# A change to a kernel

A Trainium2 kernel in raw Bass. Each change is traced through the code before it is run; then its result is given, and at the end why.

## The inputs

From the reference program:

~~~python
kernel_name = 'mk_gnn_resnorm_d4_gnn_r32_54dcc8'
~~~

The reference program's inputs, by name, type and shape:

~~~text
x: float32 [3125, 128]
src: int32 [100000]
dst: int32 [100000]
edge_type_8: int32 [100000]
L0_gnn_W1: float32 [128, 128]
L0_gnn_b1: float32 [128]
L0_gnn_W2: float32 [128, 128]
L0_gnn_b2: float32 [128]
L1_gnn_weight: float32 [8, 128, 128]
L1_gnn_self_weight: float32 [128, 128]
L1_gnn_bias: float32 [128]
L2_gnn_W_self: float32 [128, 128]
L2_gnn_b_self: float32 [128]
L2_gnn_W_neigh: float32 [128, 128]
L2_gnn_b_neigh: float32 [128]
L2_gnn_W_gate: float32 [128, 256]
L2_gnn_b_gate: float32 [128]
L2_gnn_ln_gamma: float32 [128]
L2_gnn_ln_beta: float32 [128]
L3_gnn_W1: float32 [128, 512]
L3_gnn_a_src1: float32 [8, 64]
L3_gnn_a_dst1: float32 [8, 64]
L3_gnn_b1: float32 [512]
L3_gnn_W2: float32 [512, 512]
L3_gnn_a_src2: float32 [8, 64]
L3_gnn_a_dst2: float32 [8, 64]
L3_gnn_b2: float32 [512]
L3_gnn_W3: float32 [512, 128]
L3_gnn_a_src3: float32 [1, 128]
L3_gnn_a_dst3: float32 [1, 128]
L3_gnn_b3: float32 [128]
~~~

## The kernel

This version passes the check below. Parts that the changes do not touch are left out, as marked.

~~~python
from contextlib import ExitStack
import concourse.bass as bass
from concourse import mybir
F32 = mybir.dt.float32
I32 = mybir.dt.int32
F16 = mybir.dt.float16
ALU = mybir.AluOpType
ACT = mybir.ActivationFunctionType
AX = mybir.AxisListType.X
P = 128
N = 3125
E = 100000
D = 128
R = 8
HEADS, HID = 8, 64
HC = HEADS * HID
HALF = (HC + HEADS) // 2
N_LOOP = 625
WINDOWS = -(-N // P)
W = WINDOWS + WINDOWS % 2
NP = W * P
B = 4
GROUP = B * P
GROUPS = -(-E // GROUP)
V = GROUPS + WINDOWS - 1
UNROLL = 4
AHEAD = 3
TILES = -(-E // P)
T_PAD = -(-TILES // UNROLL) * UNROLL
DEG_LO = 25
DEG_HI = N // DEG_LO
CW = 16
CW_BLOCK = P // CW
C_WINDOWS = WINDOWS * CW_BLOCK
CB = 2
C_GROUPS = -(-E // (CB * P))
CV = -(-(C_GROUPS + C_WINDOWS - 1) // UNROLL) * UNROLL
C_COLS = WINDOWS * CW
RING = 8
STORE_LAG = 4
LOOP_W = -(-N_LOOP // P)
ROW = HC + 2 * HEADS
LN_EPS = 1e-5
SLOPE = 0.2
TINY = 1e-37
N_CONST = 13
assert V % UNROLL == 0 and W % 2 == 0 and DEG_HI * DEG_LO == N and CW_BLOCK == RING
PHASES = [("blocks", "plain"), ("dense", "gcn1"), ("blocks", "plain"), ("dense", "gcn2"),
          ("dense", "rel"), ("dense", "self"), ("pass", "norm"), ("blocks", "plain"), ("dense", "mix"), ("dense", "gate"),
          ("dense", "h1"), ("pass", "att8"), ("dense", "h2"), ("pass", "att8"), ("dense", "h3"), ("blocks", "att1")]
L0_SUM1, L0_SUM2, L2_SUM = (k for k, x in enumerate(PHASES) if x == ("blocks", "plain"))
N_WEIGHTS = 9 + 2 + 2 + 3 + 6 + 2 + 3
DENSE = {"gcn1": (1, D, 0), "gcn2": (1, D, 0), "rel": (1, R * D, R * D), "self": (1, D, 0), "mix": (2, D, 0),
# ... lines 54 to 68 left out
def before(phase, name):
    return sum(gained(*PHASES[k]).get(name, 0) for k in range(phase))
def gnn_kernel(nc, a, out):
    ctx = ExitStack()
    with ctx:
        def sb(name, shape, dt=F32):
            return ctx.enter_context(nc.sbuf_tensor(name, shape, dt))
        def ps(name, shape):
            return ctx.enter_context(nc.psum_tensor(name, shape, F32))
        sems = {}
        def sem(name):
            if name not in sems:
                sems[name] = ctx.enter_context(nc.semaphore(name))
            return sems[name]
        c_matrix = nc.dram_tensor("c_matrix", [WINDOWS, P, CW_BLOCK, C_COLS], F32).ap()
        degree_rows = nc.dram_tensor("degree_rows", [NP * R], F32).ap()
        rel_table = nc.dram_tensor("rel_table", [NP, R * D], F32).ap()
        att_table = [nc.dram_tensor(f"att_table{k}", [NP, ROW], F32).ap() for k in range(2)]
        target_rows = nc.dram_tensor("target_rows", [2, NP], F32).ap()
# ... lines 88 to 92 left out
        iota_visit = sb("iota_visit", [P, CV])
        iota_row = sb("iota_row", [P, C_WINDOWS])
        iota_node = sb("iota_node", [P, DEG_LO])
        iota_deg = sb("iota_deg", [P, DEG_LO * R], F16)
        iota_16 = sb("iota_16", [P, P], F16)
        iota_c = sb("iota_c", [P, C_COLS], F16)
        window_of = sb("window_of", [P, V + UNROLL], I32)
        c_window = sb("c_window", [P, CV], I32)
        c_slot = sb("c_slot", [P, CV], I32)
        c_keep = sb("c_keep", [P, CV])
        c_end = sb("c_end", [P, C_WINDOWS], I32)
        edge_row = sb("edge_row", [P, V + AHEAD, B], I32)
        edge_rel_row = sb("edge_rel_row", [P, V + AHEAD, B], I32)
# ... lines 106 to 114 left out
        ab = sb("ab", [P, W, 2 * HEADS])
        rel_degree = sb("rel_degree", [P, DEG_LO * R])
        node_degree = sb("node_degree", [P, DEG_LO])
        uf = sb("uf", [P, W, 2 * HEADS])
        tv = sb("tv", [P, W, 2 * HEADS])
# ... lines 120 to 133 left out
        rows_g = sb("rows_g", [P, 2, B, ROW])
        rows_w = sb("rows_w", [P, 2, B, HC + HEADS])
        onehot = sb("onehot", [P, UNROLL, B, P])
        onehot_t = sb("onehot_t", [P, 2, B, P])
        index_now = sb("index_now", [P, UNROLL, B], I32)
        factor = sb("factor", [P, B, 2 * HEADS])
        coef = sb("coef", [P, B])
# ... lines 141 to 146 left out
        CH, CCH = -(-GROUPS // P), -(-C_GROUPS // P)
        taken = [0]
        def scratch(cols, dt=F32):
            part = flat[:, taken[0]:taken[0] + cols]
            taken[0] += cols
            assert taken[0] <= W * (HC + HEADS)
            return part if dt is F32 else part.bitcast(dt)
# ... lines 154 to 157 left out
        select = scratch(CH * V).rearrange("p (c v) -> p c v", c=CH)
        c_select = scratch(CCH * CV).rearrange("p (c v) -> p c v", c=CCH)
        free_order = scratch(2 * T_PAD, I32).rearrange("p (k t) -> p k t", k=2)
        deg_hi, deg_lo, deg_tmp = scratch(T_PAD), scratch(T_PAD), scratch(T_PAD)
        deg_int = scratch(T_PAD, I32)
        g_flat = rows_g[:, :, :, :].rearrange("p s b c -> p (s b c)")
        w_flat = rows_w[:, :, :, :].rearrange("p s b c -> p (s b c)")
        TH = 100
        below = w_flat[:, 0:TH * DEG_LO].rearrange("p (k d) -> p k d", k=TH)
        above = sb("above", [P, C_WINDOWS])
        step_row = sb("step_row", [P, C_WINDOWS])
        step_int = sb("step_int", [P, C_WINDOWS], I32)
        step_col = sb("step_col", [P, 4])
        window_f = sb("window_f", [P, CV])
        group_f = sb("group_f", [P, CV])
        reached = w_flat[:, 0:2 * CV].rearrange("p (c v) -> p c v", c=2)
        c_lo = sb("c_lo", [P, CV + 1, CB])
        c_key = sb("c_key", [P, CV + 1, CB])
        deg_hot = w_flat[:, 0:UNROLL * DEG_LO * R // 2].bitcast(F16).rearrange("p (u c) -> p u c", u=UNROLL)
        hi_hot = g_flat[:, CW_BLOCK * C_COLS:CW_BLOCK * C_COLS + UNROLL * P // 2].bitcast(F16).rearrange("p (u c) -> p u c", u=UNROLL)
        lo_hot = onehot[:, :, :, :].rearrange("p u b c -> p (u b c)")[:, 0:UNROLL * CB * P // 2].bitcast(F16) \
            .rearrange("p (u b c) -> p u b c", u=UNROLL, b=CB)
        key_hot = w_flat[:, 0:UNROLL * CB * C_COLS // 2].bitcast(F16).rearrange("p (u b c) -> p u b c", u=UNROLL, b=CB)
        c_int = tile_t[:, :, :].rearrange("p s c -> p (s c)")[:, 0:CV].bitcast(I32).rearrange("p (k v) -> p k v", k=2)
        ring = g_flat[:, 0:RING * C_COLS].rearrange("p (k c) -> p k c", k=RING)
        cat = flat[:, 0:W * 2 * D].rearrange("p (w c) -> p w c", w=W)
        z = flat[:, W * 2 * D:W * 3 * D].rearrange("p (w c) -> p w c", w=W)
        acc = flat[:, W * 3 * D:W * (4 * D + 1)].rearrange("p (w c) -> p w c", w=W)
        spare = rows_w[:, :, :, :].rearrange("p s b c -> p (s b c)")[:, 0:W * D].rearrange("p (w c) -> p w c", w=W)
        setup_rows = g_flat
        c_block = flat[:, 0:2 * CW_BLOCK * C_COLS].rearrange("p (s d h) -> p s d h", s=2, h=WINDOWS)
        slope1 = g_flat[:, 0:CW_BLOCK * C_COLS].rearrange("p (d h) -> p d h", h=WINDOWS)
        slope2 = flat[:, W * 2 * D:W * 2 * D + CW_BLOCK * C_COLS].rearrange("p (d h) -> p d h", h=WINDOWS)
        h_one = w_flat[:, 0:W * (D + 1)].rearrange("p (w c) -> p w c", w=W)
        target_now = tile_t[:, :, 0:2 * P].rearrange("p s (k d) -> p s k d", k=2)
        att_rows = {"h1": setup_rows[:, 0:2 * HC].rearrange("p (k c) -> p k c", k=2),
                    "h2": setup_rows[:, 2 * HC:4 * HC].rearrange("p (k c) -> p k c", k=2),
                    "h3": setup_rows[:, 4 * HC:4 * HC + 2 * D].rearrange("p (k c) -> p k c", k=2)}
# ... lines 196 to 198 left out
        ps_t = ps("ps_t", [P, 2, 512])
        ps_v = ps("ps_v", [P, 2, 512])
        BIAS = {}
        for k, name in enumerate(["L0_gnn_b1", "L0_gnn_b2", "L1_gnn_bias", "L2_gnn_b_self", "L2_gnn_b_neigh",
                                  "L2_gnn_b_gate", "L2_gnn_ln_gamma", "L2_gnn_ln_beta", "L3_gnn_b3"]):
            BIAS[name] = rows[:, k * D:(k + 1) * D]
        def over_windows(row):
            return row.unsqueeze(1).to_broadcast([P, W, row.shape[-1]])
        def over_features(column, n=D):
            return column.unsqueeze(2).to_broadcast([P, column.shape[1], n])
        def gather_table(phase):
            att_before = sum(1 for k in range(phase) if PHASES[k] == ("pass", "att8"))
            kind = PHASES[phase][1]
            if kind == "norm":
                return rel_table.rearrange("n (r c) -> (n r) c", c=D), edge_rel_row, D
            return att_table[att_before], edge_row, ROW
        def lookup_values(kind):
            return (rel_norm, R) if kind == "norm" else (tv, 2 * HEADS)
        def loop_tiles(eng, head, body):
            head()
            body(0, 0, 0, False)
            body(1, 1, 0, False)
            with eng.Fori(1, W // 2 - 1) as i:
                body(i * 2, 0, i, False)
                body(i * 2 + 1, 1, i, False)
            body(W - 2, 0, W // 2 - 1, False)
            body(W - 1, 1, W // 2 - 1, True)
        def loop_blocks(eng, body):
            body(0, 0, 0)
            body(1, 1, 0)
            with eng.Fori(1, WINDOWS // 2) as i:
                body(i * 2, 0, i)
                body(i * 2 + 1, 1, i)
            body(WINDOWS - 1, 0, WINDOWS // 2)
        def later(n, at):
            return not isinstance(n, int) or n >= at
        def loop_visits(eng, head, body, tail, visits=V):
            head()
            for n in range(UNROLL):
                body(n, n)
            with eng.Fori(1, visits // UNROLL) as i:
                for k in range(UNROLL):
                    body(i * UNROLL + k, k)
            tail()
        N_TARGETS = (CW, P)
        N_EDGE_LOADS = 2 * (-(-(C_GROUPS - 1) // P) + 1) + 3 * (-(-(GROUPS - 1) // P) + 1)
        WALKS = [(C_WINDOWS, CV, C_GROUPS, CB, 2), (WINDOWS, V, GROUPS, B, 3)]
        def ordered(walk, k, b, half):
            if walk == 0:
                return (ps_sum, ps_tail, ps_t, ps_v)[2 * k + b][:, half, 0:CV // 2]
            return (ps_tail, ps_sum, ps_t)[k][:, b // 2, b % 2 * 256 + half * (V // 2):b % 2 * 256 + (half + 1) * (V // 2)]
        block = ctx.enter_context(nc.Block())
        @block.sync
        def _(sp):
            sp.wait_ge(sem("lists_cleared"), 3)
            for k, name in enumerate(["dst", "edge_type_8"]):
                whole = E // P
                sp.dma_start(free_order[:, k, 0:whole], a[name][0:whole * P].rearrange("(p t) -> p t", p=P)).then_inc(sem("free_loaded"), 16)
                sp.dma_start(free_order[0:E - whole * P, k, whole:whole + 1],
                             a[name][whole * P:E].rearrange("(p t) -> p t", t=1)).then_inc(sem("free_loaded"), 16)
            for lists, names, groups, size in ((c_raw, ("src", "dst"), C_GROUPS, CB * P), (raw, ("src", "dst", "edge_type_8"), GROUPS, GROUP)):
                for k, name in enumerate(names):
                    for g in range(0, groups - 1, P):
# ... lines 262 to 272 left out
                sp.dma_start(row, a[name].partition_broadcast(P)).then_inc(sem("weights_loaded"), 16)
# ... lines 274 to 284 left out
                    sp.dma_start(att_rows[name][:, k, :], a[f"L3_gnn_a_{side}{layer}"].rearrange("h c -> (h c)").partition_broadcast(P)).then_inc(sem("weights_loaded"), 16)
            for k in range(2):
                sp.dma_start(bias_wide[:, k, :], a[f"L3_gnn_b{k + 1}"].partition_broadcast(P)).then_inc(sem("weights_loaded"), 16)
# ... lines 288 to 293 left out
            sp.wait_ge(sem("c_walk_ready"), 1)
            for w in range(RING - STORE_LAG, RING):
                sp.sem_inc(sem(f"c_stored{w}"), 16)
            with sp.Fori(0, WINDOWS) as j:
                for w in range(CW_BLOCK):
                    end = sp.value_load(c_end[0:1, bass.ds(j * CW_BLOCK + w, 1)], min_val=1, max_val=CV)
                    sp.wait_ge(sem("c_added"), end)
                    sp.dma_start(c_matrix[bass.ds(j, 1), :, w, :].rearrange("j p c -> p (j c)"), ring[:, w, :]).then_inc(sem(f"c_stored{w}"), 16)
                    sp.wait_ge(sem(f"c_stored{(w - STORE_LAG) % RING}"), j * 16 + 16)
                    sp.sem_inc(sem("c_windows_free"), 1)
            for w in range(RING - STORE_LAG, RING):
                sp.wait_ge(sem(f"c_stored{w}"), WINDOWS * 16 + 16)
                sp.sem_inc(sem("c_windows_free"), 1)
            att = 0
            for phase, (kind, what) in enumerate(PHASES):
                if kind == "blocks":
# ... lines 310 to 315 left out
                    def load_block(j, s, turn):
                        if later(j, 2):
                            sp.wait_ge(sem("block_summed"), summed + j - 1)
                        sp.dma_start(flat[:, s * CW_BLOCK * C_COLS:(s + 1) * CW_BLOCK * C_COLS],
                                     c_matrix[bass.ds(j, 1), :, :, :].rearrange("j p w c -> p (j w c)")).then_inc(sem(f"block_loaded{s}"), 16)
                        if what == "att1":
                            for k in range(2):
                                sp.dma_start(tile_t[:, s, k * P:(k + 1) * P], target_rows[k, bass.ds(j * P, P)].partition_broadcast(P)
                                             ).then_inc(sem(f"target_loaded{s}"), 16)
                    loop_blocks(sp, load_block)
                if kind == "dense" and DENSE[what][2]:
                    cols = DENSE[what][2]
                    table = {"rel": rel_table, "h1": att_table[0], "h2": att_table[1]}[what]
                    copied, stored = before(phase, "product_copied"), before(phase, "row_stored")
                    with sp.Fori(0, W // 2) as i:
                        for s in range(2):
                            sp.wait_ge(sem("product_copied"), copied + i * 2 + s + 1)
                            sp.dma_start(table[bass.ds((i * 2 + s) * P, P), 0:cols], tile_out[:, s, 0:cols]).then_inc(sem(f"row_stored{s}"), 16)
                    for s in range(2):
                        sp.wait_ge(sem(f"row_stored{s}"), stored + W // 2 * 16)
# ... lines 336 to 347 left out
        def _(pool):
# ... lines 349 to 356 left out
            pool.iota(iota_col[:, :], pattern=[[1, P]], base=0, channel_multiplier=0,
                      allow_small_or_imprecise_dtypes=True).then_inc(sem("constants"), 1)
            pool.iota(iota_part[:, :], pattern=[[0, 1]], base=0, channel_multiplier=1,
                      allow_small_or_imprecise_dtypes=True).then_inc(sem("constants"), 1)
            pool.iota(iota_rel[:, :, :], pattern=[[0, B], [1, R]], base=0, channel_multiplier=0,
                      allow_small_or_imprecise_dtypes=True).then_inc(sem("constants"), 1)
            for tile, pattern, base, across in (
                    (iota_visit[:, :], [[1, CV]], 0, 0), (iota_row[:, :], [[1, C_WINDOWS]], 0, 0), (iota_node[:, :], [[1, DEG_LO]], 0, DEG_LO),
                    (iota_deg[:, :], [[1, DEG_LO * R]], 0, 0), (iota_c[:, :], [[1, C_COLS]], 0, 0), (iota_16[:, :], [[1, P]], 0, 0)):
                pool.iota(tile, pattern=pattern, base=base, channel_multiplier=across,
                          allow_small_or_imprecise_dtypes=True).then_inc(sem("constants"), 1)
            pool.memset(zero_row[:, :], 0.0).then_inc(sem("constants"), 1)
            pool.iota(loop_mask[:, :], pattern=[[P, LOOP_W]], base=0, channel_multiplier=1,
                      allow_small_or_imprecise_dtypes=True).then_inc(sem("constants"), 1)
            pool.memset(ones[:, :], 1.0).then_inc(sem("constants"), 1)
            passes = 0
# ... lines 373 to 381 left out
                    def slope_one(j, s, turn):
                        pool.wait_ge(sem(f"target_loaded{s}"), turn * 32 + 32)
                        if later(j, 1):
                            pool.wait_ge(sem("slopes_joined"), j)
                        pool.tensor_tensor(slope1, uf[:, 0:WINDOWS, 0].unsqueeze(1).to_broadcast([P, P, WINDOWS]),
                                           target_now[:, s, 0, :].unsqueeze(2).to_broadcast([P, P, WINDOWS]), ALU.mult
                                           ).then_inc(sem("slope1_made"), 1)
# ... lines 389 to 415 left out
        def functions_before(what):
            if what not in ("att8", "att1"):
                return []
            nh, at = (HEADS if what == "att8" else 1), 0
            return [(uf[:, :, at:at + nh], ACT.Exp, 1.0), (uf[:, :, at + nh:at + 2 * nh], ACT.Exp, SLOPE),
                    (tv[:, :, 0:nh], ACT.Exp, 1 - SLOPE), (tv[:, :, nh:2 * nh], ACT.Exp, SLOPE - 1)]
        def functions_after(what):
            norm = [(stat[:, :], ACT.Sqrt, 1.0)]
            if what in ("gcn2", "norm", "att1"):
                return norm
            if what == "gate":
                return [(z, ACT.Sigmoid, 1.0)] + norm + norm
            if what == "att8":
                return [(setup_rows[:, 0:n * HC], ACT.Exp, 1.0) for n in elu_parts()]
            return []
        def elu_parts():
            most = 2 * B * ROW // HC
            return [min(most, W - w) for w in range(0, W, most)]
        @block.scalar
        def _(act):
# ... lines 436 to 441 left out
            for phase, (kind, what) in enumerate(PHASES):
# ... lines 443 to 446 left out
                if kind == "blocks":
                    summed = before(phase, "block_summed")
                    cols = D + 1 if what == "att1" else D
                    def copy_block(j, s, turn):
                        act.wait_ge(sem("block_summed"), summed + j + 1)
                        act.activation(acc[:, bass.ds(j, 1), 0:cols], ps_sum[:, s:s + 1, 0:cols], ACT.Copy).then_inc(sem("block_copied"), 1)
                    loop_blocks(act, copy_block)
                if kind == "pass":
# ... lines 455 to 457 left out
                    def stage_index(n, k):
                        if later(n, UNROLL):
                            act.wait_ge(sem("sum_ready"), summed + n - UNROLL + 1)
                        act.activation(index_now[:, k % UNROLL:k % UNROLL + 1, :], index[:, bass.ds(n, 1), :], ACT.Copy).then_inc(sem("index_staged"), 1)
                    def copy_onehot(m, k):
                        s = k % 2
                        act.wait_ge(sem("transposed"), turned + m + 1)
                        if later(m, 2):
                            act.wait_ge(sem("looked_up"), looked + m - 1)
                        act.activation(onehot_t[:, s, :, :].rearrange("p b c -> p (b c)"), ps_t[:, s, :],
                                       ACT.Copy).then_inc(sem("transposed_copied"), 1)
                    def start():
                        for n in range(AHEAD):
                            stage_index(n, n)
                        copy_onehot(0, 0)
                        copy_onehot(1, 1)
                    def visit(n, k):
                        copy_onehot(n + 2, k + 2)
                        stage_index(n + AHEAD, k + AHEAD)
                    loop_visits(act, start, visit, lambda: None)
                elif kind == "dense":
                    chunks, cols, to_table = DENSE[what]
                    turned, product, stored = (before(phase, x) for x in ("tile_transposed", "product_ready", "row_stored"))
                    def copy_tile(w, s):
                        act.wait_ge(sem("tile_transposed"), turned + w + 1)
                        if later(w, 2):
                            act.wait_ge(sem("product_ready"), product + w - 1)
                        act.activation(tile_t[:, s, 0:chunks * P], ps_t[:, s, 0:chunks * P], ACT.Copy).then_inc(sem("tile_copied"), 1)
                    def copy_product(w, s, turn):
                        act.wait_ge(sem("product_ready"), product + w + 1)
                        if what == "h3":
                            act.activation(h_one[:, bass.ds(w, 1), 0:D], ps_sum[:, s:s + 1, 0:D], ACT.Copy)
                            act.activation(ab[:, bass.ds(w, 1), 0:2], ps_sum[:, s:s + 1, D:D + 2], ACT.Copy).then_inc(sem("product_copied"), 1)
                            return
                        if not to_table:
                            act.activation(z[:, bass.ds(w, 1), :], ps_sum[:, s:s + 1, 0:D], ACT.Copy).then_inc(sem("product_copied"), 1)
                            return
                        if later(w, 2):
                            act.wait_ge(sem(f"row_stored{s}"), stored + turn * 16)
                        act.activation(tile_out[:, s, 0:min(to_table, 512)], ps_sum[:, s, 0:min(to_table, 512)], ACT.Copy)
                        if what == "rel":
                            last = act.activation(tile_out[:, s, 512:1024], ps_tail[:, s, :], ACT.Copy)
                        else:
                            last = act.activation(ab[:, bass.ds(w, 1), :], ps_tail[:, s:s + 1, 0:2 * HEADS], ACT.Copy)
                        last.then_inc(sem("product_copied"), 1)
                    def tile(w, s, turn, last):
                        if not last:
                            copy_tile(w + 1, 1 - s)
                        copy_product(w, s, turn)
                    loop_tiles(act, lambda: copy_tile(0, 0), tile)
                for buffer, f, scale in functions_after(what):
                    asked += 1
                    act.wait_ge(sem("function_asked"), asked)
                    act.activation(buffer, buffer, f, scale=scale).then_inc(sem("function_done"), 1)
        @block.tensor
        def _(pe):
            def degree_tile(t, k):
                pe.wait_ge(sem("degree_col_ready"), t + 1)
                pe.matmul(ps_v[:, 0, 0:DEG_LO * R], hi_hot[:, k, :], deg_hot[:, k, :],
                          start=(isinstance(t, int) and t == 0), stop=True, skip_group_check=True).then_inc(sem("degree_added"), 1)
            loop_visits(pe, lambda: None, degree_tile, lambda: None, T_PAD)
            for n, (windows, visits, groups, tiles, values) in enumerate(WALKS):
                pe.wait_ge(sem("above_ready"), n + 1)
                pe.matmul(ps_v[:, 0, 0:windows - 1], ones[:, :], above[:, 0:windows - 1], start=True, stop=True)
                for c in range(-(-(windows - 1) // P)):
                    k = min(P, windows - 1 - c * P)
                    last = pe.matmul(ps_v[0:k, 1, c:c + 1], above[:, c * P:c * P + k], ones[:, 0:1], start=True, stop=True)
                last.then_inc(sem("above_summed"), 1)
                pe.wait_ge(sem("reached_ready"), n + 1)
                parts = -(-(windows - 1) // P)
                for half in range(2):
                    for c in range(parts):
                        k = min(P, windows - 1 - c * P)
                        last = pe.matmul(ps_t[:, half, 0:visits // 2], ones[0:k, :], reached[0:k, c, half * (visits // 2):(half + 1) * (visits // 2)],
                                         start=(c == 0), stop=(c == parts - 1))
                last.then_inc(sem("windows_summed"), 1)
                pe.wait_ge(sem("select_ready"), n + 1)
                pick, source = (c_select, c_list) if n == 0 else (select, p_list)
                chunks = -(-groups // P)
                for k in range(values):
                    for b in range(tiles):
                        for half in range(2):
                            for c in range(chunks):
                                last = pe.matmul(ordered(n, k, b, half), source[:, c, k, b * P:(b + 1) * P],
                                                 pick[:, c, half * (visits // 2):(half + 1) * (visits // 2)], start=(c == 0), stop=(c == chunks - 1))
                last.then_inc(sem("lists_ordered"), 1)
            pe.wait_ge(sem("weights_loaded"), 16 * N_WEIGHTS)
            pe.wait_ge(sem("lists_taken"), 2)
            for k in range(4):
                last = pe.transpose(ps_t[:, 0, k * P:(k + 1) * P], tile_in[:, 0, k * P:(k + 1) * P], ident[:, :])
            last.then_inc(sem("weights_turned"), 1)
            pe.wait_ge(sem("weights_ready"), 2 + 1)
            def count_pairs(n, k):
                pe.wait_ge(sem("c_key_ready"), n + 1)
                if later(n, 2):
                    pe.wait_ge(sem("c_added"), n - 1)
                for b in range(CB):
                    last = pe.matmul(ps_sum[:, k % 2, 0:C_COLS], lo_hot[:, k, b, :], key_hot[:, k, b, :], start=(b == 0), stop=(b == CB - 1))
                last.then_inc(sem("c_summed"), 1)
            loop_visits(pe, lambda: None, count_pairs, lambda: None, CV)
            for phase, (kind, what) in enumerate(PHASES):
                at = {x: before(phase, x) for x in ("onehot_ready", "transposed_copied", "weighted", "gathered", "sum_added",
                                                    "tile_staged", "tile_copied", "product_copied", "block_copied", "block_weighed",
                                                    "block_loaded0", "block_loaded1")}
                if kind == "blocks":
                    rows_of = {L0_SUM1: z, L0_SUM2: z, L2_SUM: x_cur}.get(phase, h_one)
                    cols = D + 1 if what == "att1" else D
                    if what == "att1":
                        pe.wait_ge(sem("targets_ready"), 1)
                        pe.transpose(ps_v[0:2 * W, 0, 0:P], tile_in[:, 0, 0:2 * W], ident[:, :]).then_inc(sem("targets_transposed"), 1)
                    pe.wait_ge(sem("blocks_begun"), 1 + sum(PHASES[k][0] == "blocks" for k in range(phase)))
                    def sum_block(j, s, turn):
                        pe.wait_ge(sem(f"block_loaded{s}"), at[f"block_loaded{s}"] + turn * 16 + 16)
                        if what == "att1":
                            pe.wait_ge(sem("block_weighed"), at["block_weighed"] + j + 1)
                        if later(j, 2):
                            pe.wait_ge(sem("block_copied"), at["block_copied"] + j - 1)
                        for h in range(WINDOWS):
                            counts = slope2[:, :, h] if what == "att1" else c_block[:, s, :, h]
                            last = pe.matmul(ps_sum[:, s, 0:cols], counts, rows_of[:, h, 0:cols], start=(h == 0), stop=(h == WINDOWS - 1))
                        last.then_inc(sem("block_summed"), 1)
                    loop_blocks(pe, sum_block)
                elif kind == "pass":
                    values, n_values = lookup_values(what)
                    def turn_onehot(m, k):
                        s, o = k % 2, k % UNROLL
                        pe.wait_ge(sem("onehot_ready"), at["onehot_ready"] + m + 1)
                        for b in range(B):
                            last = pe.transpose(ps_t[:, s, b * P:(b + 1) * P], onehot[:, o, b, :], ident[:, :])
                        last.then_inc(sem("transposed"), 1)
                    def look_up(m, k):
                        s = k % 2
                        window = pe.value_load(window_of[0:1, bass.ds(m, 1)], min_val=0, max_val=WINDOWS - 1)
                        if later(m, 2):
                            pe.wait_ge(sem("weighted"), at["weighted"] + m - 1)
                        pe.wait_ge(sem("transposed_copied"), at["transposed_copied"] + m + 1)
                        for b in range(B):
                            last = pe.matmul(ps_v[:, s, b * n_values:(b + 1) * n_values], onehot_t[:, s, b, :],
                                             values[:, bass.ds(window, 1), 0:n_values], start=True, stop=True)
                        last.then_inc(sem("looked_up"), 1)
                    def sum_rows(n, k):
                        s = k % 2
                        pe.wait_ge(sem("weighted"), at["weighted"] + n + 1)
                        if later(n, 2):
                            pe.wait_ge(sem("sum_added"), at["sum_added"] + n - 1)
                        for b in range(B):
# ... lines 604 to 613 left out
                    def visit(n, k):
                        look_up(n + 1, k + 1)
                        turn_onehot(n + 2, k + 2)
                        sum_rows(n, k)
                    def start():
                        turn_onehot(0, 0)
                        look_up(0, 0)
                        turn_onehot(1, 1)
                    loop_visits(pe, start, visit, lambda: None)
                else:
                    chunks, cols, to_table = DENSE[what]
                    weights = {"gcn1": w_gcn[:, 0:1, :], "gcn2": w_gcn[:, 1:2, :], "rel": w_rel[:, :, :].rearrange("p r c -> p (r c)").unsqueeze(1),
                               "self": w_self[:, :].unsqueeze(1), "mix": w_mix, "gate": w_gate, "h1": w_h1, "h2": w_h2, "h3": w_h3}[what]
                    def turn_tile(w, s):
                        pe.wait_ge(sem("tile_staged"), at["tile_staged"] + w + 1)
                        if later(w, 2):
                            pe.wait_ge(sem("tile_copied"), at["tile_copied"] + w - 1)
                        for c in range(chunks):
                            last = pe.transpose(ps_t[:, s, c * P:(c + 1) * P], tile_in[:, s, c * P:(c + 1) * P], ident[:, :])
                        last.then_inc(sem("tile_transposed"), 1)
                    def product(w, s):
                        pe.wait_ge(sem("tile_copied"), at["tile_copied"] + w + 1)
                        if later(w, 2):
                            pe.wait_ge(sem("product_copied"), at["product_copied"] + w - 1)
                        for c in range(chunks):
                            for lo, bank in ((0, ps_sum), (512, ps_tail)):
                                n = min(512, cols - lo)
                                if n > 0:
                                    last = pe.matmul(bank[:, s, 0:n], tile_t[:, s, c * P:(c + 1) * P], weights[:, c, lo:lo + n],
                                                     start=(c == 0), stop=(c == chunks - 1))
                        last.then_inc(sem("product_ready"), 1)
                    def tile(w, s, turn, last):
                        if not last:
                            turn_tile(w + 1, 1 - s)
                        product(w, s)
                    loop_tiles(pe, lambda: turn_tile(0, 0), tile)
        @block.vector
        def _(dve):
            steps = 0
            def step(ins):
                nonlocal steps
                steps += 1
                ins.then_inc(sem("dve_step"), 1)
                dve.wait_ge(sem("dve_step"), steps)
            asked = 0
            def ask():
                nonlocal asked
                asked += 1
                dve.sem_inc(sem("function_asked"), 1)
                dve.wait_ge(sem("function_done"), asked)
            def tt(out_, x, y, op):
                step(dve.tensor_tensor(out_, x, y, op))
            def layer_norm(x, scratch):
                step(dve.tensor_reduce(stat[:, :], x, AX, ALU.add))
                step(dve.tensor_scalar(stat[:, :], stat[:, :], 1.0 / D, None, ALU.mult))
                tt(x, x, over_features(stat[:, :]), ALU.subtract)
                tt(scratch, x, x, ALU.mult)
                step(dve.tensor_reduce(stat[:, :], scratch, AX, ALU.add))
                step(dve.tensor_scalar(stat[:, :], stat[:, :], 1.0 / D, LN_EPS, ALU.mult, ALU.add))
                ask()
                step(dve.reciprocal(stat[:, :], stat[:, :]))
                tt(x, x, over_features(stat[:, :]), ALU.mult)
            dve.wait_ge(sem("constants"), N_CONST)
            dve.wait_ge(sem("free_loaded"), 64)
            step(dve.tensor_copy(deg_hi, free_order[:, 0, :]))
            step(dve.tensor_scalar(deg_lo, deg_hi, 1.0 / DEG_LO, 0.5 / DEG_LO - 0.5, ALU.mult, ALU.add))
            step(dve.tensor_copy(deg_int, deg_lo))
            step(dve.tensor_copy(deg_lo, deg_int))
            step(dve.scalar_tensor_tensor(out=deg_hi, in0=deg_lo, scalar=-float(DEG_LO), in1=deg_hi, op0=ALU.mult, op1=ALU.add))
            step(dve.tensor_scalar(deg_hi, deg_hi, float(R), None, ALU.mult))
            step(dve.tensor_copy(deg_tmp, free_order[:, 1, :]))
            tt(deg_tmp, deg_tmp, deg_hi, ALU.add)
            step(dve.tensor_copy(deg_hi, deg_lo))
            step(dve.tensor_copy(deg_lo, deg_tmp))
            dve.sem_inc(sem("degree_keys_ready"), 1)
            def degree_col(t, k):
                if later(t, UNROLL):
                    dve.wait_ge(sem("degree_added"), t - UNROLL + 1)
                dve.tensor_scalar(hi_hot[:, k, :], iota_16[:, :], deg_hi[:, bass.ds(t, 1)], None, ALU.is_equal)
                dve.tensor_scalar(deg_hot[:, k, :], iota_deg[:, :], deg_lo[:, bass.ds(t, 1)], None, ALU.is_equal).then_inc(sem("degree_col_ready"), 1)
            loop_visits(dve, lambda: None, degree_col, lambda: None, T_PAD)
            dve.wait_ge(sem("degree_added"), T_PAD)
            step(dve.tensor_copy(rel_degree[:, :], ps_v[:, 0, 0:DEG_LO * R]))
            dve.sem_inc(sem("degree_rows_made"), 1)
            step(dve.tensor_reduce(node_degree[:, :], rel_degree[:, :].rearrange("p (d r) -> p d r", r=R), AX, ALU.add))
            dve.wait_ge(sem("edges_loaded"), 16 * N_EDGE_LOADS)
            for n, (windows, visits, groups, tiles, values) in enumerate(WALKS):
                size = N_TARGETS[n]
                for k in range(0, windows - 1, TH):
                    m = min(TH, windows - 1 - k)
                    step(dve.tensor_scalar(step_row[:, 0:m], iota_row[:, k:k + m], 1.0, float(size), ALU.add, ALU.mult))
                    tt(below[:, 0:m, :], iota_node[:, :].unsqueeze(1).to_broadcast([P, m, DEG_LO]),
                       step_row[:, 0:m].unsqueeze(2).to_broadcast([P, m, DEG_LO]), ALU.is_ge)
                    tt(below[:, 0:m, :], below[:, 0:m, :], node_degree[:, :].unsqueeze(1).to_broadcast([P, m, DEG_LO]), ALU.mult)
                    step(dve.tensor_reduce(above[:, k:k + m], below[:, 0:m, :], AX, ALU.add))
                dve.sem_inc(sem("above_ready"), 1)
                int_list, float_list = ((c_raw, c_list), (raw, p_list))[n]
                for k in range(values):
                    step(dve.tensor_scalar(float_list[:, :, k, :], int_list[:, :, k, :], 1.0 if k == 1 else 0.0, None, ALU.add if k == 1 else ALU.max))
                dve.wait_ge(sem("above_summed"), n + 1)
                shift = (tiles * P).bit_length() - 1
                parts = -(-(windows - 1) // P)
                step(dve.tensor_scalar(step_int[:, 0:windows - 1], ps_v[:, 0, 0:windows - 1], -1.0, float(E), ALU.mult, ALU.add))
                step(dve.tensor_scalar(step_int[:, 0:windows - 1], step_int[:, 0:windows - 1], shift, None, ALU.arith_shift_right))
                step(dve.tensor_copy(step_row[:, 0:windows - 1], step_int[:, 0:windows - 1]))
# ... lines 719 to 723 left out
                for c in range(parts):
                    k = min(P, windows - 1 - c * P)
                    step(dve.tensor_scalar(step_int[0:k, c:c + 1], ps_v[0:k, 1, c:c + 1], -1.0, float(E), ALU.mult, ALU.add))
                    step(dve.tensor_scalar(step_int[0:k, c:c + 1], step_int[0:k, c:c + 1], shift, None, ALU.arith_shift_right))
                    step(dve.tensor_copy(step_col[0:k, c:c + 1], step_int[0:k, c:c + 1]))
# ... lines 729 to 738 left out
                for c in range(-(-groups // P)):
                    step(dve.tensor_scalar(pick[:, c, :], group_f[:, 0:visits], float(-c * P), iota_part[:, 0:1], ALU.add, ALU.is_equal))
                dve.sem_inc(sem("select_ready"), 1)
                if n == 0:
                    step(dve.tensor_copy(c_window[:, :], window_f[:, :]))
                    step(dve.tensor_scalar(c_slot[:, :], c_window[:, :], RING - 1, None, ALU.bitwise_and))
                    step(dve.memset(c_keep[:, 0:1], 0.0))
                    tt(c_keep[:, 1:CV], window_f[:, 1:CV], window_f[:, 0:CV - 1], ALU.is_equal)
                else:
                    step(dve.memset(window_of[:, :], 0))
# ... lines 749 to 777 left out
                    step(dve.memset(edge_dst[:, V:V + 2, :], -1.0))
                    step(dve.memset(edge_row[:, V:V + AHEAD, :], 0))
                    step(dve.memset(edge_rel_row[:, V:V + AHEAD, :], 0))
                dve.sem_inc(sem("lists_taken"), 1)
            step(dve.tensor_scalar(loop_mask[:, :], loop_mask[:, :], float(N_LOOP), None, ALU.is_lt))
            dve.wait_ge(sem("weights_loaded"), 16 * N_WEIGHTS)
            for name, weight, heads, c_head in (("h1", w_h1, HEADS, HID), ("h2", w_h2, HEADS, HID), ("h3", w_h3, 1, D)):
                cols = heads * c_head
                for c in range(DENSE[name][0]):
                    for side in range(2):
                        tt(setup_product[:, 0:cols], weight[:, c, 0:cols], att_rows[name][:, side, :], ALU.mult)
                        step(dve.tensor_reduce(weight[:, c, cols + side * heads:cols + (side + 1) * heads],
                                               setup_product[:, 0:cols].rearrange("p (h c) -> p h c", h=heads), AX, ALU.add))
            dve.sem_inc(sem("weights_ready"), 1)
            step(dve.memset(ring, 0.0))
            dve.sem_inc(sem("c_windows_free"), RING - STORE_LAG)
            dve.sem_inc(sem("c_walk_ready"), 1)
            def source_column(n, k):
                if later(n, UNROLL):
                    dve.wait_ge(sem("c_summed"), n - UNROLL + 1)
                for b in range(CB):
                    dve.tensor_scalar(lo_hot[:, k % UNROLL, b, :], iota_16[:, :],
                                      c_lo[:, bass.ds(n, 1), b:b + 1].rearrange("p v b -> p (v b)"), None, ALU.is_equal)
                    last = dve.tensor_scalar(key_hot[:, k % UNROLL, b, :], iota_c[:, :],
                                             c_key[:, bass.ds(n, 1), b:b + 1].rearrange("p v b -> p (v b)"), None, ALU.is_equal)
                last.then_inc(sem("c_key_ready"), 1)
            def add_window(n, k):
                window = dve.value_load(c_window[0:1, bass.ds(n, 1)], min_val=0, max_val=C_WINDOWS - 1)
                slot = dve.value_load(c_slot[0:1, bass.ds(n, 1)], min_val=0, max_val=RING - 1)
                dve.wait_ge(sem("c_windows_free"), window + 1)
                dve.wait_ge(sem("c_summed"), n + 1)
                if later(n, 1):
                    dve.wait_ge(sem("c_added"), n)
                dve.scalar_tensor_tensor(out=ring[:, bass.ds(slot, 1), :].rearrange("p k c -> p (k c)"),
                                         in0=ring[:, bass.ds(slot, 1), :].rearrange("p k c -> p (k c)"),
                                         scalar=c_keep[:, bass.ds(n, 1)], in1=ps_sum[:, k % 2, 0:C_COLS],
                                         op0=ALU.mult, op1=ALU.add).then_inc(sem("c_added"), 1)
            def count_visit(n, k):
                source_column(n + 1, k + 1)
                if later(n, 1):
                    add_window(n - 1, k + 1)
            loop_visits(dve, lambda: source_column(0, 0), count_visit, lambda: add_window(CV - 1, 1), CV)
            dve.wait_ge(sem("c_windows_free"), RING + C_WINDOWS)
            dve.wait_ge(sem("x_loaded"), 32)
            dve.wait_ge(sem("degrees_loaded"), 16)
            step(dve.tensor_reduce(count[:, :], rel_norm[:, :, :], AX, ALU.add))
            step(dve.tensor_scalar(dis[:, :], count[:, :], 1.0, None, ALU.add))
            ask()
# ... lines 826 to 830 left out
            for phase, (kind, what) in enumerate(PHASES):
# ... lines 832 to 836 left out
                if what in ("att8", "att1"):
# ... lines 838 to 849 left out
                    if what == "att1":
                        step(dve.tensor_copy(tile_in[:, 0, 0:2 * W].rearrange("p (k w) -> p w k", k=2), tv[:, :, 0:2]))
                        dve.sem_inc(sem("targets_ready"), 1)
                        dve.wait_ge(sem("targets_transposed"), 1)
                        step(dve.tensor_copy(tile_in[0:2 * W, 1, 0:P], ps_v[0:2 * W, 0, 0:P]))
                    dve.sem_inc(sem("factors_made"), 1)
                    tt(ab[:, 0:LOOP_W, 0:2 * nh], uf[:, 0:LOOP_W, 0:2 * nh], tv[:, 0:LOOP_W, 0:2 * nh], ALU.mult)
# ... lines 857 to 868 left out
                if kind == "blocks":
                    dve.sem_inc(sem("blocks_begun"), 1)
                    if what == "att1":
                        def weigh_block(j, s, turn):
                            shape = [P, P, WINDOWS]
                            dve.wait_ge(sem(f"target_loaded{s}"), turn * 32 + 32)
                            if later(j, 1):
                                dve.wait_ge(sem("block_summed"), at["block_summed"] + j)
                            dve.tensor_tensor(slope2, uf[:, 0:WINDOWS, 1].unsqueeze(1).to_broadcast(shape),
# ... lines 878 to 886 left out
                elif kind == "pass":
                    dve.sem_inc(sem("pass_begun"), 1)
                    def make_onehot(m, k):
                        if later(m, UNROLL):
                            dve.wait_ge(sem("sum_ready"), at["sum_ready"] + m - UNROLL + 1)
                        for b in range(B):
                            last = dve.tensor_scalar(onehot[:, k % UNROLL, b, :], iota_col[:, :],
                                                     edge_dst[:, bass.ds(m, 1), b:b + 1].rearrange("p v b -> p (v b)"), None, ALU.is_equal)
                        last.then_inc(sem("onehot_ready"), 1)
                    def relations(n, s):
                        return dve.tensor_tensor(rel_hot[:, s, :, :], iota_rel[:, :, :],
                                                 edge_type[:, bass.ds(n, 1), :].rearrange("p v b -> p (v b)").unsqueeze(2).to_broadcast([P, B, R]),
                                                 ALU.is_equal)
# ... lines 900 to 948 left out
                    def visit(n, k):
                        make_onehot(n + 2, k + 2)
                        weigh(n, k)
                        if later(n, 1):
                            add_sum(n - 1, k + 1)
                    def start():
                        make_onehot(0, 0)
                        make_onehot(1, 1)
# ... lines 957 to 960 left out
                else:
# ... lines 962 to 964 left out
                    def stage(w, s, turn, last):
                        if later(w, 2):
                            dve.wait_ge(sem("tile_transposed"), at["tile_transposed"] + w - 1)
                        dve.tensor_copy(tile_in[:, s:s + 1, 0:chunks * P], source[:, bass.ds(w, 1), 0:chunks * P]).then_inc(sem("tile_staged"), 1)
                    loop_tiles(dve, lambda: None, stage)
                    dve.wait_ge(sem("product_copied"), at["product_copied"] + W)
# ... lines 971 to 1034 left out
def kernel(**inputs):
# ... lines 1036 to 1040 left out
    for name, value in inputs.items():
        value = np.ascontiguousarray(value)
        arrays[f"in_{name}"] = value
        args[name] = nc.dram_tensor(f"in_{name}", value.shape, mybir.dt.from_np(value.dtype), kind="ExternalInput").ap()
    result = nc.dram_tensor("result", (N, D), F32, kind="ExternalOutput").ap()
# ... lines 1046 to 1048 left out
~~~

## The check

Each version is built for the chip and then run in the instruction-level simulator with its race detector on. The run must end, and the outputs must be finite and agree with the reference within bounds. A version can fail by a data race, a semaphore race, a deadlock, NaN or inf, wrong values, a read of memory that it has not written, or a refusal by the build. The simulator fills memory that was never written with NaN and refuses most reads of bytes that still belong to an earlier tile. The race detector takes semaphore waits and drains, with what follows from them, as order. Queue order serves between TensorE's matmuls and transposes, except in the row-tile case below; on another engine it does not order a compute instruction's write after an earlier compute instruction's read, whatever the distance. It also counts as data races, when nothing orders them, two engines on one PSUM bank and 32-partition quadrant, reads included; two matmuls from different row tiles of one tiling mode into one bank and quadrant; and two Pool instructions in which different Q7 cores both read or both write the same 16 partitions, the cores being counted from each operand's start partition. A wait on an engine's compute instruction covers its earlier compute instructions. Most reads of SBUF or PSUM bytes last written under another tensor's name are refused, padding included.

## Change 1, to the kernel above

~~~diff
--- before.py
+++ after.py
@@ -26,7 +26,7 @@
 UNROLL = 4
 AHEAD = 3
 TILES = -(-E // P)
-T_PAD = -(-TILES // UNROLL) * UNROLL
+T_PAD = -(-TILES // (2 * UNROLL)) * 2 * UNROLL
 DEG_LO = 25
 DEG_HI = N // DEG_LO
 CW = 16
@@ -173,8 +173,8 @@
         reached = w_flat[:, 0:2 * CV].rearrange("p (c v) -> p c v", c=2)
         c_lo = sb("c_lo", [P, CV + 1, CB])
         c_key = sb("c_key", [P, CV + 1, CB])
-        deg_hot = w_flat[:, 0:UNROLL * DEG_LO * R // 2].bitcast(F16).rearrange("p (u c) -> p u c", u=UNROLL)
-        hi_hot = g_flat[:, CW_BLOCK * C_COLS:CW_BLOCK * C_COLS + UNROLL * P // 2].bitcast(F16).rearrange("p (u c) -> p u c", u=UNROLL)
+        deg_hot = w_flat[:, 0:UNROLL * DEG_LO * R].bitcast(F16).rearrange("p (u c) -> p u c", u=2 * UNROLL)
+        hi_hot = g_flat[:, RING * C_COLS:RING * C_COLS + UNROLL * P].bitcast(F16).rearrange("p (u c) -> p u c", u=2 * UNROLL)
         lo_hot = onehot[:, :, :, :].rearrange("p u b c -> p (u b c)")[:, 0:UNROLL * CB * P // 2].bitcast(F16) \
             .rearrange("p (u b c) -> p u b c", u=UNROLL, b=CB)
         key_hot = w_flat[:, 0:UNROLL * CB * C_COLS // 2].bitcast(F16).rearrange("p (u b c) -> p u b c", u=UNROLL, b=CB)
@@ -240,6 +240,12 @@
                 for k in range(UNROLL):
                     body(i * UNROLL + k, k)
             tail()
+        def loop_batches(eng, body):
+            body(0, 0)
+            body(1, 1)
+            with eng.Fori(1, T_PAD // UNROLL // 2) as i:
+                body(i * 2, 0)
+                body(i * 2 + 1, 1)
         N_TARGETS = (CW, P)
         N_EDGE_LOADS = 2 * (-(-(C_GROUPS - 1) // P) + 1) + 3 * (-(-(GROUPS - 1) // P) + 1)
         WALKS = [(C_WINDOWS, CV, C_GROUPS, CB, 2), (WINDOWS, V, GROUPS, B, 3)]
@@ -511,11 +517,13 @@
                     act.activation(buffer, buffer, f, scale=scale).then_inc(sem("function_done"), 1)
         @block.tensor
         def _(pe):
-            def degree_tile(t, k):
-                pe.wait_ge(sem("degree_col_ready"), t + 1)
-                pe.matmul(ps_v[:, 0, 0:DEG_LO * R], hi_hot[:, k, :], deg_hot[:, k, :],
-                          start=(isinstance(t, int) and t == 0), stop=True, skip_group_check=True).then_inc(sem("degree_added"), 1)
-            loop_visits(pe, lambda: None, degree_tile, lambda: None, T_PAD)
+            def degree_batch(j, s):
+                pe.wait_ge(sem("degree_batch_ready"), j + 1)
+                for k in range(UNROLL):
+                    last = pe.matmul(ps_v[:, 0, 0:DEG_LO * R], hi_hot[:, s * UNROLL + k, :], deg_hot[:, s * UNROLL + k, :],
+                                     start=(isinstance(j, int) and j == 0 and k == 0), stop=True, skip_group_check=True)
+                last.then_inc(sem("degree_batch_added"), 1)
+            loop_batches(pe, degree_batch)
             for n, (windows, visits, groups, tiles, values) in enumerate(WALKS):
                 pe.wait_ge(sem("above_ready"), n + 1)
                 pe.matmul(ps_v[:, 0, 0:windows - 1], ones[:, :], above[:, 0:windows - 1], start=True, stop=True)
@@ -548,6 +556,8 @@
             last.then_inc(sem("weights_turned"), 1)
             pe.wait_ge(sem("weights_ready"), 2 + 1)
             def count_pairs(n, k):
+                window = pe.value_load(c_window[0:1, bass.ds(n, 1)], min_val=0, max_val=C_WINDOWS - 1)
+                pe.wait_ge(sem("c_windows_free"), window + 1)
                 pe.wait_ge(sem("c_key_ready"), n + 1)
                 if later(n, 2):
                     pe.wait_ge(sem("c_added"), n - 1)
@@ -686,13 +696,16 @@
             step(dve.tensor_copy(deg_hi, deg_lo))
             step(dve.tensor_copy(deg_lo, deg_tmp))
             dve.sem_inc(sem("degree_keys_ready"), 1)
-            def degree_col(t, k):
-                if later(t, UNROLL):
-                    dve.wait_ge(sem("degree_added"), t - UNROLL + 1)
-                dve.tensor_scalar(hi_hot[:, k, :], iota_16[:, :], deg_hi[:, bass.ds(t, 1)], None, ALU.is_equal)
-                dve.tensor_scalar(deg_hot[:, k, :], iota_deg[:, :], deg_lo[:, bass.ds(t, 1)], None, ALU.is_equal).then_inc(sem("degree_col_ready"), 1)
-            loop_visits(dve, lambda: None, degree_col, lambda: None, T_PAD)
-            dve.wait_ge(sem("degree_added"), T_PAD)
+            def degree_onehots(j, s):
+                if later(j, 2):
+                    dve.wait_ge(sem("degree_batch_added"), j - 1)
+                for k in range(UNROLL):
+                    tile, slot = bass.ds(j * UNROLL + k, 1), s * UNROLL + k
+                    dve.tensor_scalar(hi_hot[:, slot, :], iota_16[:, :], deg_hi[:, tile], None, ALU.is_equal)
+                    last = dve.tensor_scalar(deg_hot[:, slot, :], iota_deg[:, :], deg_lo[:, tile], None, ALU.is_equal)
+                last.then_inc(sem("degree_batch_ready"), 1)
+            loop_batches(dve, degree_onehots)
+            dve.wait_ge(sem("degree_batch_added"), T_PAD // UNROLL)
             step(dve.tensor_copy(rel_degree[:, :], ps_v[:, 0, 0:DEG_LO * R]))
             dve.sem_inc(sem("degree_rows_made"), 1)
             step(dve.tensor_reduce(node_degree[:, :], rel_degree[:, :].rearrange("p (d r) -> p d r", r=R), AX, ALU.add))
@@ -793,8 +806,6 @@
             dve.sem_inc(sem("c_windows_free"), RING - STORE_LAG)
             dve.sem_inc(sem("c_walk_ready"), 1)
             def source_column(n, k):
-                if later(n, UNROLL):
-                    dve.wait_ge(sem("c_summed"), n - UNROLL + 1)
                 for b in range(CB):
                     dve.tensor_scalar(lo_hot[:, k % UNROLL, b, :], iota_16[:, :],
                                       c_lo[:, bass.ds(n, 1), b:b + 1].rearrange("p v b -> p (v b)"), None, ALU.is_equal)
@@ -802,9 +813,7 @@
                                              c_key[:, bass.ds(n, 1), b:b + 1].rearrange("p v b -> p (v b)"), None, ALU.is_equal)
                 last.then_inc(sem("c_key_ready"), 1)
             def add_window(n, k):
-                window = dve.value_load(c_window[0:1, bass.ds(n, 1)], min_val=0, max_val=C_WINDOWS - 1)
                 slot = dve.value_load(c_slot[0:1, bass.ds(n, 1)], min_val=0, max_val=RING - 1)
-                dve.wait_ge(sem("c_windows_free"), window + 1)
                 dve.wait_ge(sem("c_summed"), n + 1)
                 if later(n, 1):
                     dve.wait_ge(sem("c_added"), n)
~~~

### Trace

1. The diff, in order.
 - `T_PAD` rounds to a multiple of 8.
 - `deg_hot` becomes 8 slots in `w_flat`, and `hi_hot` 8 slots in `g_flat` from `RING * C_COLS`.
 - New `loop_batches`.
 - PE `degree_batch`: four matmuls into `ps_v` bank 0 per `degree_batch_ready`, one `degree_batch_added`.
 - PE `count_pairs` gains a `c_window` load and a `c_windows_free` wait.
 - DVE `degree_onehots` replaces `degree_col`, and the final wait becomes 196.
 - `source_column` loses its `c_summed` wait.
 - `add_window` loses its window load and `c_windows_free` wait.

2. Shapes. TILES = ceil(100000/128) = 782. The old T_PAD was 784 and the new one is ceil(782/8)*8 = 784, so scratch does not move. C_COLS = 25*16 = 400 and RING*C_COLS = 3200, the old start as well. `hi_hot` covers floats 3200:3712, which is 1024 F16, 8 by 128. `g_flat` has 2*4*528 = 4224 columns. `deg_hot` covers 0:800, which is 1600 F16, 8 by 200, inside the 4160 of `w_flat`. Slot starts are multiples of 400 or 256 bytes, so both are element-aligned.

3. Does anything else touch the grown bytes while the degree loop runs? SP may load `att_rows` early; these end at 4*512 + 256 = 2304, below 3200. `ring` covers 0:3200. `below`, `reached` and `key_hot` in `w_flat` are written by DVE after `dve.wait_ge(sem("degree_batch_added"), T_PAD // UNROLL)`. No printed access meets 3456:3712 or 400:800 in that time.

4. Batch counts. `loop_batches` runs 0 and 1, then i = 1..97 gives 2..195, 196 batches in all. 784//4 = 196 equals the final wait. The columns read are j*4+k, at most 195*4+3 = 783, the last column.

5. Can DVE overwrite a slot that a matmul still reads? Batch 2 writes slots 0..3 after `degree_batch_added` >= 1, so batch 0 is finished. Batch 100 waits for 99, so batches 0..98 are finished. Batch 195 (slots 4..7) waits for 194, which covers batch 193. In each case batch j-2 is included, since the increment sits on the last of four matmuls and the Trainium skill's TensorE page states that matmuls complete in program order.

6. Does PE read a slot too soon? Batch j waits for `degree_batch_ready` >= j+1, attached to the last `deg_hot` write, and the wait covers the seven DVE writes before it. DVE at batch 0 or 1 waits for nothing, so the exchange starts. At batch j DVE needs batch j-2, whose one-hots are already signalled, so there is no cycle.

7. Accumulation. `start` is true only for j == 0 and k == 0 of the unrolled batch; the symbolic batches give False. The first matmul clears the bits of bank 0 over all quadrants, and 783 add to it, as the Trainium skill's PSUM page describes for a group. The loop body holds no second start. `rel_degree` is read after 196, so PE and DVE do not meet on that bank. The sums are the same ones.

8. The removed wait in `source_column`: is the four-slot reuse still held? Column m writes slot m%4, last read by visit m-4, so `c_summed` >= m-3 is needed. `count_visit(n)` calls `source_column(n + 1, k + 1)` and then `add_window(n - 1, k + 1)`. Thus before column m, DVE has passed `add_window(m-3)`, which waits for `c_summed` >= m-2.
 - m = 4 (n = 3): `add_window(1)` passed with `c_summed` >= 2; visit 0 needs 1.
 - m = 5, first in the loop (n = 4): `add_window(2)` passed with >= 3; visit 1 needs 2.
 - m = 300: `add_window(297)` gave >= 298; 297 is needed.
 - m = 592 (n = 591): `add_window(589)` gave >= 590; 589 is needed.
 The remaining wait is one stronger than the removed one. Column 592 also exists, as `c_lo` and `c_key` have CV+1 = 593 entries (C_GROUPS 391, 391+199 = 590, rounded to 592).

9. Who writes `c_window` before PE loads it? DVE writes it in walk 0 inside `step`, then increments `lists_taken`; PE has passed `pe.wait_ge(sem("lists_taken"), 2)`. Visits 0..591 stay inside its columns. The load is I32 from partition 0, the form that `look_up` uses on PE with `window_of`.

10. The moved wait: is a ring slot still protected against its store? The first visit n of window X makes PE wait for `c_windows_free` >= X+1. DVE gives 4 at once; SP step w brings it to w+5, so SP step X-4 must be past. That step waited on the store of window X-8, which holds slot X%8. For X = 8: step 4 waits on `c_stored0` >= 16, the store of window 0. For X = 12, step 8 (j = 1, w = 0) waits on `c_stored4` >= 32, which is the preload plus the store of window 4. PE then issues the matmuls, whose last increments `c_summed`, and DVE writes the ring after `c_summed` >= n+1. The chain DMA, SP, PE, DVE consists of waits throughout.

11. Can PE now stall for ever, holding visit n earlier than DVE did? It needs SP step X-4, hence `c_added` >= `c_end` of window X-4, which asks only for visits before n. PE has summed all of those. DVE reaches `add_window(n-1)` after `source_column(n+1)`, which now waits on nothing from PE. Each older add needs only its own sum. SP's other wait is for an already issued store. The computation of `c_end` is partly left out but is unchanged, and the old DVE wait rested on the same values. No cycle results.

12. Can different increments meet the moved wait? DVE adds 4, then increments `c_walk_ready`, and SP starts only after that. So the increments have one order: value 5 is always SP's first. The initial preload goes to `c_stored4..7`, untouched here. The total is 4+200+4 = 208 = `RING + C_WINDOWS`, so DVE's final wait is met. PE reaching its wait before DVE's 4 simply waits.

13. PSUM in the count walk: PE still waits for `c_added` >= n-1 before reusing half n%2, and `add_window(n)` still waits for `c_summed` >= n+1. The `c_added` >= n wait before the DVE ring update also remains, covering the read of the previous sum in the same slot.

14. Names: the old `degree_added` and `degree_col_ready` disappear from every printed line, and two new names replace them, so the semaphore count stays level. The left-out parts of `add_sum`, `gained`, `gather`, `kernel`, `sum_rows`, `weigh` and `weigh_block` are not altered.

15. Weighing. No printed fault survives. The riskiest new access is the DVE ring update without its own store wait; it is closed by PE's `pe.wait_ge(sem("c_windows_free"), window + 1)` together with DVE's `dve.wait_ge(sem("c_summed"), n + 1)`. The removed slot wait is closed by the latter line too. The forecast is a pass.

Verdict before the run: it passes the check (chance of passing: 93 in 100).

### Result

The version passed the check.

## Why change 1 passed

A near version failed with a data race:

~~~text
RaceCondition: Single-core race (core 0)
WRITE(rows_g) without proper synchronization with prior op READ(rows_g) which is PE instruction #9, but this WRITE is only synchronized with PE instructions through #0. The current op is SDMA packets on HWDGE queue of SP (qSPDynamicHW) engines 0,1,2,3,4,5,6,7,8,9,10,11,12,13,14,15 (#43 on engine 0).
Prior Instruction I-2231 :  PE Matmult wait:S[degree_batch_ready]>=R[PE_tmp_2228] out=[dt.float32@ps_v_set:[[1024, 128], [1, 200]]] in=[dt.float16@rows_w_set:[[8320, 128], [1, 200]], dt.float16@rows_g_set:[[8448, 128], [1, 128]]] start_tensor_calc=False stop_tensor_calc=True tile_size=(128, 128) tile_position=(0, 0) 
[cut]
~~~

From that version to this one:

~~~diff
--- before.py
+++ after.py
@@ -175,5 +175,5 @@
         c_key = sb("c_key", [P, CV + 1, CB])
         deg_hot = w_flat[:, 0:UNROLL * DEG_LO * R].bitcast(F16).rearrange("p (u c) -> p u c", u=2 * UNROLL)
-        hi_hot = g_flat[:, 0:UNROLL * P].bitcast(F16).rearrange("p (u c) -> p u c", u=2 * UNROLL)
+        hi_hot = g_flat[:, RING * C_COLS:RING * C_COLS + UNROLL * P].bitcast(F16).rearrange("p (u c) -> p u c", u=2 * UNROLL)
         lo_hot = onehot[:, :, :, :].rearrange("p u b c -> p (u b c)")[:, 0:UNROLL * CB * P // 2].bitcast(F16) \
             .rearrange("p (u b c) -> p u b c", u=UNROLL, b=CB)
~~~

The easiest break was the home of the enlarged `hi_hot`. It borrows `rows_g`, and SP's `sp.dma_start(att_rows[name][:, k, :], ...)` writes `setup_rows`, also `rows_g`, columns 0:2304. No printed line makes SP wait for the degree matmuls before these loads.

The passing line starts at `RING * C_COLS` = 3200, so eight 128-element F16 slots take 3200:3712 of 4224 columns and share no byte with the loads. The unchanged kernel had the same start, as `CW_BLOCK * C_COLS`.

The near version put `hi_hot` at `g_flat[:, 0:UNROLL * P]`, columns 0:512. The message names an SP-queue write of `rows_g` against a degree matmul's read of `rows_g_set`, waiting on `degree_batch_ready`. The write is synchronized with PE only through #0, while the reader is #9. The part of the message shown gives the write's tensor, `rows_g`, but not its columns; among the printed SP loads only the `att_rows` loads write that tensor, so they are the likely ones. The deciding rule, from the check: an overlapping DMA write needs a wait after another engine's read, here PE's. Disjoint columns need none.

The moved waits also hold. PE waits for `window + 1` before summing, and DVE writes the ring only after `c_summed` >= n+1. Since `add_window(m-3)` precedes column m, `c_summed` >= m-2 is known where slot reuse needs m-3.

On a chip. No chip run of this version is shown, and a pass in the simulator leaves that open.

The trace in hindsight. The forecast was right. Step 3 decided it: it set the end of `att_rows`, 4*512 + 256 = 2304, against the start at 3200, the very overlap that the near version ran into. Recounted: 784/4 = 196 batches, columns up to 783, `add_window(589)` giving 590 where 589 is needed, and 4+200+4 = 208. Step 11 took the unchanged `c_end` values on trust, since their computation is partly left out, and step 3 covered printed accesses only. The pass settles both doubts for the simulator: the visit walk ended and no race was found. Step 15 ranked the ring update as the riskiest access, though the near run failed on the placement that step 3 had closed.

To carry over. When a borrowed scratch view is enlarged or moved, compare its columns with every DMA destination in the same tensor whose queue does not wait for the view's readers, early weight loads included. When a wait moves to another engine, follow the chain of waits back to the protected write.
